# A change to a kernel

A Trainium2 kernel in raw Bass. Each change is traced through the code before it is run; then its result is given, and at the end why.

## The inputs

From the reference program:

~~~python
kernel_name = 'mk_audio_tower_d2_tok_audfeat512_r4_ba1c73'
~~~

The reference program's inputs, by name, type and shape:

~~~text
x: float32 [32, 750, 64]
L0_tok_W: float32 [1024, 128]
L0_tok_b: float32 [128]
L0_tok_gamma: float32 [128]
L0_tok_beta: float32 [128]
L0_attn_A_log: float32 [128, 16]
L0_attn_ln_gamma: float32 [128]
L0_attn_ln_beta: float32 [128]
L0_attn_delta_W: float32 [128, 1]
L0_attn_delta_b: float32 [1]
L0_attn_B_W: float32 [128, 2048]
L0_attn_B_b: float32 [2048]
L0_attn_C_W: float32 [128, 2048]
L0_attn_C_b: float32 [2048]
L0_attn_D_W: float32 [128, 128]
L0_attn_D_b: float32 [128]
L0_attn_D_scale: float32 [128]
L0_attn_key_W: float32 [128, 64]
L0_attn_key_b: float32 [64]
L0_attn_recall_W: float32 [64, 128]
L0_attn_recall_b: float32 [128]
L0_attn_gate_W: float32 [128, 1]
L0_attn_gate_b: float32 [1]
L0_attn_M: float32 [64, 64]
L0_ffn_w_gating: float32 [128, 6]
L0_ffn_gamma: float32 [128]
L0_ffn_w1: float32 [6, 128, 512]
L0_ffn_w2: float32 [6, 512, 128]
L1_attn_qkv_w: float32 [384, 128]
L1_attn_qkv_b: float32 [384]
L1_attn_rpb: float32 [16, 13]
L1_attn_proj_w: float32 [128, 128]
L1_attn_proj_b: float32 [128]
L1_ffn_router_w: float32 [11, 128]
L1_ffn_W1: float32 [6, 128, 341]
L1_ffn_b1: float32 [6, 341]
L1_ffn_W2: float32 [6, 341, 128]
L1_ffn_b2: float32 [6, 128]
~~~

## The kernel

This version passes the check below. Parts that the changes do not touch are left out, as marked.

~~~python
import math
from contextlib import ExitStack
import concourse.bass as bass
from concourse import mybir
def audio_tower(nc, t, out):
    f32 = mybir.dt.float32
    f32r = mybir.dt.float32r
    ALU = mybir.AluOpType
    ACT = mybir.ActivationFunctionType
    AX = mybir.AxisListType.X
    B, L, D = out.shape
    CB = 4
    NCH = B // CB
    NP = NCH // 2
    CT = CB * L
    TOK = B * L
    G = L + 1
    NS = 16
    NE = 6
    HID = 512
    HT = HID // D
    FF = 341
    FT = 3
    FR = FF - 2 * D
    K = 7
    HEADS = 16
    OH = K * HEADS
# ... lines 28 to 45 left out
    with ctx:
        def sb(name, shape, dt=f32):
            return ctx.enter_context(nc.sbuf_tensor("s_" + name, shape, dt))
        def sem(name):
            return ctx.enter_context(nc.semaphore(name))
        xfm = sb("xfm", [128, TOK])
        xnfm = sb("xnfm", [128, TOK])
        H = sb("H", [L, B, D])
        cols = sb("cols", [128, NCOL])
        rows = sb("rows", [128, 4, D])
        ident = sb("ident", [128, 128])
        wprep = sb("wprep", [128, 6, 128])
        w_D = sb("w_D", [128, 128])
        w_mem = sb("w_mem", [128, 128])
        MR = sb("MR", [64, 128])
        keyb = sb("keyb", [64, 1])
        unused = sb("unused", [128, 2])
        mem_b = sb("mem_b", [128, 1])
        stat = sb("stat", [L, 2, CB, 6])
        mv = sb("mv", [L, 2, CB, 2])
        rstd = sb("rstd", [L, 2, CB])
# ... lines 67 to 73 stand in the diff
        A_half = sb("A_half", [128, NS])
        A_neg = sb("A_neg", [128, NS])
        A_c = sb("A_c", [128, NS])
        gate = sb("gate", [L, B])
        slot = sb("slot", [L, B], mybir.dt.uint32)
        R_COLS = 10 * TOK + 1
        R = sb("R", [128, R_COLS])
        psum = ctx.enter_context(nc.psum_tensor("psum", [128, 8, 512], f32))
        x_sorted = nc.dram_tensor("x_sorted", (NTILE * TS, D), f32, kind="Internal").ap()
# ... lines 83 to 86 left out
        def take(*shape, parts=128):
            n = 1
            for s in shape:
                n *= s
            view = R[0:parts, taken[0]:taken[0] + n]
            taken[0] += n
            assert taken[0] <= R_COLS
            if len(shape) > 1:
                ax = "abcd"[:len(shape)]
                view = view.rearrange("p (" + " ".join(ax) + ") -> p " + " ".join(ax),
                                      **{x: s for x, s in zip(ax, shape)})
            return view
        def bank(b, parts=128, n=CT):
            return psum[0:parts, b, 0:n]
        def bank_tm(b):
            return psum[0:L, b, 0:CB * D].rearrange("p (j d) -> p j d", j=CB)
# ... lines 103 to 111 left out
        def wait_apart(eng, s, value):
            eng.wait_ge(s, value)
            eng.sem_inc(apart, 1)
# ... lines 115 to 133 left out
        def fm(tile, c):
            return tile[:, bass.ds(c * CT, CT)]
        def seqs(tile, c):
            return tile[:, bass.ds(c * CB, CB), :]
        def col(name, k=0):
            return cols[:, at[name] + k:at[name] + k + 1]
        class Norm:
            def __init__(self, tag, n):
# ... lines 142 to 147 left out
                self.xT_free = sem(tag + "_xT_free")
        def norm_stats(dve, nm, step, src, u):
# ... lines 150 to 154 left out
            ins.then_inc(nm.var_ready, 1)
        def norm_pool(pool, nm, step, u, c, ready, two):
# ... lines 157 to 159 left out
            if two:
# ... lines 161 to 164 left out
                step.add(pool.tensor_tensor(pa[:, u, :], pa[:, u, :], mv[:, u, :, 1], ALU.mult))
                step.wait(True)
                step.add(pool.tensor_scalar(pa[:, u, :], pa[:, u, :], 1.0, EPS, ALU.mult, ALU.add))
                step.wait()
                wait_apart(pool, nm.xs1_ready, c + 1)
                last = pool.tensor_tensor(rstd2[:, u, :], pa[:, u, :], mhalf[:, :], ALU.pow)
            last.then_inc(ready, 1)
        def norm_apply(dve, nm, u, c, two=False):
            dve.wait_ge(nm.xT_ready, nm.n * (c + 1))
# ... lines 174 to 180 stand in the diff
            wait_apart(act, nm.xs_ready, c + 1)
# ... lines 182 to 191 stand in the diff
                if w:
                    pe.wait_ge(nm.xs1_ready, c + 3)
                else:
                    pe.wait_ge(nm.xs_ready, c + 1)
# ... lines 196 to 208 stand in the diff
                    ins = act.activation(fm(xnfm, c), bank(b), ACT.Identity, scale=scale, bias=bias)
                ins.then_inc(nm.xT_free, 1)
        fresh()
        w_emb = take(4, 2, D)
# ... lines 213 to 218 stand in the diff
        nA0 = sem("a_var0_ready"), sem("a_rstd0_ready")
        xg_ready = [sem("xg_ready0"), sem("xg_ready1")]
        y_mm = sem("y_mm")
        y_fm_ready = sem("y_fm_ready")
        yT_ready = sem("yT_ready")
        yT_free = sem("yT_free")
        fresh()
        bufB = take(2, TOK)
        bufC = take(2, TOK)
        th = take(2, TOK)
        ea = take(TOK)
# ... lines 230 to 237 stand in the diff
        part = sb("part", [128, 2, NH])
        mean = sb("mean", [128, 2])
        skip_b = sb("skip_b", [128, 1])
        delta_mm, delta_act, delta_read = sem("delta_mm"), sem("delta_act"), sem("delta_read")
        wBC_ready = [sem("wBC_ready0"), sem("wBC_ready1")]
        bc_mm = sem("bc_mm")
        bc_free = sem("bc_free")
        C_ready = sem("C_ready")
        th_ready, ea_ready, ra_ready = sem("th_ready"), sem("ea_ready"), sem("ra_ready")
# ... lines 247 to 252 left out
        Y = xnfm
        sig = take(2, CT)
        cF = take(2, CT)
        lgx = take(2, CT)
# ... lines 257 to 273 left out
        prio = sb("prio", [128, 16])
# ... lines 275 to 278 left out
        before = take(L, parts=L)
# ... lines 280 to 289 left out
        tile_e = sb("tile_e", [L, NTILE], mybir.dt.int32)
# ... lines 291 to 313 left out
        taken[0] = R_COLS - B * D
        OG = take(B, D, parts=L)
        assert d_end <= R_COLS - B * D
        fresh()
        w_qkv = take(3, D)
        w_proj = take(D)
        sel = take(K, OH)
        spread = take(K, D, parts=OH)
        rpb_w = take(OH, parts=K)
# ... lines 323 to 329 stand in the diff
        pv_t = take(2, CT)
        mx = take(2, CB, HEADS, parts=L)
        sm = take(2, CB, HEADS, parts=L)
        qb = take(1)
        nE = Norm("e", 1)
        wE_ready, qb_ready = sem("wE_ready"), sem("qb_ready")
        qkv_mm, qkv_ready = sem("qkv_mm"), sem("qkv_ready")
        prod_r, S_mm, S_ready = sem("at_prod"), sem("S_mm"), sem("S_ready")
        ST_ready, sub_done, exp_done, P_ready = sem("ST_ready"), sem("sub_done"), sem("exp_done"), sem("P_ready")
# ... lines 339 to 341 left out
        v1 = take(NE, FF)
# ... lines 343 to 348 left out
        fh = take(3, FT, CT)
        facc = take(CT)
        ftmp = take(2, CT)
        fo = take(2, CB, D, parts=L)
        srep = take(CB)
        z = take(8, 16, parts=CB)
        zs = take(8, parts=CB)
        euler = take(NPART, parts=CB)
        bias_added = sem("bias_added")
        wcT = take(CB, parts=NPART)
        ew = take(NE, CB)
        ewT = take(CB, parts=NE)
        bb = take(CB)
# ... lines 362 to 367 stand in the diff
        pv_add = sem("pv_add")
        facc_add = sem("facc_add")
        f_mm, f_free = sem("f_mm"), sem("f_free")
        fo_mm, fo_free = sem("fo_mm"), sem("fo_free")
        fT_ready, out_ready = sem("fT_ready"), sem("out_ready")
        out_done = [sem("out_done0"), sem("out_done1")]
        FFN = ([(1, e, j) for e in (0, 1, 2) for j in range(FT)]
               + [(2, e, j) for e in (0, 1) for j in range(FT)]
               + [(1, 3, j) for j in range(FT)] + [(2, 2, j) for j in range(FT)]
# ... lines 377 to 381 left out
        def _(sp):
# ... lines 383 to 386 left out
            sp.dma_start(ident[:, :], t["ident"]).then_inc(wload, 16)
# ... lines 388 to 395 left out
            with sp.Fori(1, NP) as i:
                for u in range(2):
                    sp.wait_ge(y_mm, i * 2 + u + 1)
                    sp.dma_start(xg[:, u], t["xg"][bass.ds(i * 2 + u, 1)].rearrange("a p j n -> (a p) j n"))\
                        .then_inc(xg_ready[u], 16)
            with sp.Fori(0, NS // 2) as i:
                for u in range(2):
                    sp.wait_ge(w_split, i * 2 + u + 1)
                    sp.dma_start(wBC[:, u], t["wBC"][bass.ds(i * 2 + u, 1)].rearrange("a p w d -> (a p) w d"))\
# ... lines 405 to 408 left out
            for dst, name in ((before, "before"), (thr, "thr"), (tile_no, "tile_no"), (rest, "rest")):
                sp.dma_start(dst, t[name]).then_inc(w12_ready, 16)
            sp.wait_ge(scat_done, 16 * B)
            with sp.Fori(0, NTILE // 2) as i:
                for u in range(2):
                    sp.wait_ge(xT_mm, i * 2 + u + 1)
                    sp.dma_start(xt[:, u], x_sorted[bass.ds((i * 2 + u) * TS, TS)]).then_inc(xt_ready[u], 16)
            sp.wait_ge(stage_done, 4 * 4)
            for dst, name in ((w_qkv, "w_qkv"), (w_proj, "w_proj"), (sel, "sel"), (spread, "spread"),
                              (rpb_w, "rpb_w"), (posc, "posc")):
                sp.dma_start(dst, t[name]).then_inc(wE_ready, 16)
            for dst, name in ((v1, "v1"), (v2, "v2"), (v2b, "v2b"), (b1b, "b1b"), (b2, "b2"), (pw, "pw"),
                              (pwb, "pwb")):
                sp.dma_start(dst, t[name]).then_inc(wF_ready, 16)
            with sp.Fori(0, NP) as i:
                for u in range(2):
                    sp.wait_ge(out_ready, i * 2 + u + 1)
                    sp.dma_start(out[bass.ds((i * 2 + u) * CB, CB)].rearrange("b l d -> l b d"), fo[:, u])\
# ... lines 427 to 430 left out
        def _(pool):
# ... lines 432 to 446 left out
            def split_x(i):
                for u in range(2):
                    c = i * 2 + u
                    wait_apart(pool, nA.xT_free, 2 + 2 * c + 2)
                    pool.tensor_tensor(fm(xn_lo, c), fm(xnfm, c), fm(xn_hi, c).bitcast(f32), ALU.subtract)\
# ... lines 452 to 467 left out
            def split_weights(i):
                for u in range(2):
# ... lines 470 to 472 left out
                    pool.tensor_copy(w_hi[:, u], wBC[:, u]).then_inc(w_hi_ready, 1)
                    pool.wait_ge(w_hi_ready, n + 1)
                    pool.tensor_tensor(w_lo[:, u], wBC[:, u], w_hi[:, u].bitcast(f32), ALU.subtract)\
# ... lines 476 to 487 left out
            for b in range(B):
                pool.indirect_dma_start(x_sorted, bass.IndirectOffsetOnAxis(ap=slot[:, b:b + 1], axis=0),
                                        XN[:, b, :], None).then_inc(scat_done, 16)
            with pool.Fori(0, NTILE // 2) as i:
                for u in range(2):
                    wait_apart(pool, ot_ready, i * 2 + u + 3)
                    pool.dma_start(y_sorted[bass.ds((i * 2 + u) * TS, TS)], ot[:, u]).then_inc(ot_stored[u], 16)
# ... lines 495 to 497 left out
            def gather(c):
                if c >= 2:
                    pool.wait_ge(og_ready[c % 2], 16 * CB * (c // 2))
                for b in range(c * CB, (c + 1) * CB):
                    pool.indirect_dma_start(OG[:, b, :], None, y_sorted,
                                            bass.IndirectOffsetOnAxis(ap=slot[:, b:b + 1], axis=0))\
# ... lines 504 to 507 left out
            def add_experts(f, lo, hi, first_wait=None):
                for layer, e, j in FFN[lo:hi]:
                    if (layer, j) == (2, FT - 1):
                        if e == 0 and first_wait is not None:
# ... lines 512 to 520 left out
            def pool_chunk(c, u, att=True, ffn=True, out=True, nxt=True, gathers=()):
                f = c - 1
                if ffn:
                    pool.wait_ge(rt_max, f + 1)
                    pool.tensor_tensor(z[:, 1, 0:NPART], euler, z[:, 0, 0:NPART], ALU.pow).then_inc(rt_exp, 1)
                if att:
                    wait_apart(pool, nE.xs_ready, c + 1)
                    h = seqs(H, c)
# ... lines 529 to 531 left out
                if ffn:
                    add_experts(f, 0, 17, c - 1 if out else None)
                if att and nxt:
                    rstd_e(c + 1, 1 - u)
                if att:
                    for o in range(1, K):
                        wait_apart(pool, pb_free, c * K + o + 1)
                        pool.tensor_tensor(pv[:, u], pv[:, u], pv_t[:, o % 2], ALU.add).then_inc(pv_add, 1)
                        if ffn:
                            add_experts(f, 16 + o, 17 + o)
                        if o < K - 1:
                            wait_apart(pool, pv_add, c * (K - 1) + o)
                    if ffn:
                        add_experts(f, 23, 27)
                    wait_apart(pool, nF.var_ready, c + 1)
# ... lines 547 to 552 stand in the diff
            gather(2)
            gather(3)
            pool_chunk(0, 0, ffn=False, out=False, gathers=(4, 5))
            before_1 = step.n
            pool_chunk(1, 1, out=False, gathers=(6, 7))
            for i in step.loop(NP - 2, 2 * (step.n - before_1)):
                for u in range(2):
                    pool_chunk(i * 2 + 2 + u, u)
            pool_chunk(NCH - 2, 0)
            pool_chunk(NCH - 1, 1, nxt=False)
            pool_chunk(NCH, 0, att=False)
            stage_end(pool, 5)
        @block.scalar
        def _(act):
# ... lines 567 to 569 left out
            act.sem_inc(nA.xT_free, 2)
            act.sem_inc(C_ready, 2)
            def load_table(func, k):
                act.activation(unused[:, k:k + 1], ident[:, 0:1], func)
            def bias_copy(i):
                for u in range(2):
                    act.wait_ge(y_mm, i * 2 + u + 3)
                    act.wait_ge(yT_ready, i * 2 + u + 1)
                    act.activation(y_fm[:, u], bank(u), ACT.Identity, bias=col("tok_b"), scale=1.0)\
                        .then_inc(y_fm_ready, 1)
            def norms_fm(i):
                for u in range(2):
                    norm_second(act, nA, u, i * 2 + u)
                for u in range(2):
                    norm_copies(act, nA, u, i * 2 + u, (4, 5), col("ln_gamma"), col("ln_beta"), hi=xn_hi)
# ... lines 585 to 593 left out
            act.activation(dl[:, 1:1 + TOK], dl[:, 1:1 + TOK], ACT.Ln, bias=1.0, scale=1.0).then_inc(delta_act, 1)
            stage_end(act, 1)
            act.sem_inc(bc_free, 2)
            def decays(i):
                for u in range(2):
                    n = i * 2 + u
                    wait_apart(act, th_free, n + 1)
                    act.activation(th[:, u], dl[:, 1:1 + TOK], ACT.Tanh, scale=A_half[:, bass.ds(n, 1)])\
                        .then_inc(th_ready, 1)
                    wait_apart(act, ea_free, n + 1)
                    act.activation(ea, dl[:, 1:1 + TOK], ACT.Exp, scale=A_neg[:, bass.ds(n, 1)])\
                        .then_inc(ea_ready, 1)
                    wait_apart(act, ra_free, n + 1)
                    act.activation(ra[:, u], dl[:, 0:TOK], ACT.Exp, scale=A_pos[:, bass.ds(n, 1)])\
                        .then_inc(ra_ready, 1)
            def half(tile, u, h):
                return tile[:, u, h * HB * CT:(h + 1) * HB * CT].rearrange("p (s n) -> p s n", s=HB)
            def silus(i):
                for u in range(2):
                    n = i * 2 + u
                    act.wait_ge(B_free, n + 1)
                    for h in range(NH):
                        wait_apart(act, bc_mm, n * 2 * NH + h + 1)
                        act.activation(half(bufB, u, h), psum[:, h * HB:(h + 1) * HB, 0:CT], ACT.Silu,
                                       bias=cols[:, bass.ds(n + at["B_b"], 1)], scale=1.0,
# ... lines 619 to 621 left out
                    for h in range(NH):
                        wait_apart(act, bc_mm, n * 2 * NH + NH + h + 1)
                        act.activation(half(bufC, u, h), psum[:, h * HB:(h + 1) * HB, 0:CT], ACT.Silu,
                                       bias=cols[:, bass.ds(n + at["C_b"], 1)], scale=1.0).then_inc(bc_free, 1)
# ... lines 626 to 632 left out
            act.sem_inc(nC.xT_free, 2)
            def gates(i):
                for u in range(2):
                    act.wait_ge(hm_mm, i * 2 + u + 1)
                    act.wait_ge(hm_free, i * 2 + u + 1)
                    act.activation(sig[:, u], bank(2 + u), ACT.Sigmoid, bias=col("gate_b"), scale=1.0)\
                        .then_inc(sig_ready, 1)
            def logits_in(i):
                for u in range(2):
                    norm_second(act, nC, u, i * 2 + u, XN)
                for u in range(2):
                    act.wait_ge(lg_mm, i * 2 + u + 1)
                    norm_copies(act, nC, u, i * 2 + u, (6, 7), dst=lgx)
# ... lines 646 to 658 left out
            def gelu(t, u):
                act.wait_ge(hT_mm, t + 1)
                act.wait_ge(h_mm, t + 3)
                act.activation(hid[:, u], psum[:, 2 + u, 0:HID], ACT.Gelu).then_inc(hid_ready, 1)
            def rows_out(t, u, stored=None):
                if stored is not None:
                    act.wait_ge(ot_stored[u], stored)
                act.wait_ge(o_mm, t + 3)
                act.activation(ot[:, u], psum[:, 6 + u, 0:D], ACT.Copy).then_inc(ot_ready, 1)
# ... lines 668 to 679 left out
            act.sem_inc(nE.xT_free, 2)
            act.mul(qb, col("qkv_b"), SCALE).then_inc(qb_ready, 1)
            act.wait_ge(qb_ready, 1)
            norm_copies(act, nE, 0, 0, (7, 7))
            act.sem_inc(nF.xT_free, 2)
            act.sem_inc(f_free, 2)
            def gelus(f, lo, hi):
                for layer, e, j in FFN[lo:hi]:
                    if layer == 1:
                        kk = D if j < 2 else FR
                        if j == 0:
                            act.wait_ge(fo_mm, f * NE + e + 1)
                        wait_apart(act, f_mm, (f * NE + e) * FT + j + 1)
                        act.activation(fh[0:kk, e % 3, j], bank(j % 2 if e % 2 == 0 else (j + 1) % 2, kk), ACT.Gelu,
                                       bias=col("b1", 2 * e + j) if j < 2 else b1b[:, e:e + 1], scale=1.0)\
                            .then_inc(f_free, 1)
            def act_chunk(c, u, att=True, ffn=True, nxt=True):
                f = c - 1
                if att:
                    for k, b in enumerate((6, 7, 3)):
                        act.wait_ge(qkv_mm, c * 3 + k + 1)
                        act.activation(qkv[:, u, k], bank(b), ACT.Identity,
                                       bias=qb if k == 0 else col("qkv_b", k),
# ... lines 703 to 711 stand in the diff
                    if ffn:
                        load_table(ACT.Gelu, 1)
                if ffn:
                    gelus(f, 9, 17)
                if att:
                    act.wait_ge(PT_ready, c + 1)
                    act.activation(P_fm[:, u], bank(3, OH), ACT.Copy).then_inc(P_fm_ready, 1)
                if ffn:
                    gelus(f, 17, NF)
# ... lines 721 to 729 stand in the diff
                    act_chunk(i * 2 + u, u)
            act_chunk(NCH - 2, 0)
            act_chunk(NCH - 1, 1, nxt=False)
            act_chunk(NCH, 0, att=False)
            stage_end(act, 5)
        @block.vector
        def _(dve):
            step = Tally(dve, dve_step)
            dve.wait_ge(wload, N_PREP)
# ... lines 739 to 748 left out
            step.add(dve.tensor_scalar(A_half[:, :], A_inj[:, :], 0.5, None, ALU.mult))
            step.add(dve.tensor_scalar(A_neg[:, :], A_inj[:, :], -1.0, None, ALU.mult))
            step.add(dve.reciprocal(A_c[:, :], A_inj[:, :]))
            step.wait()
            step.add(dve.tensor_scalar(A_c[:, :], A_c[:, :], 0.5, None, ALU.mult))
            dve.wait_ge(prep_mm, 1)
            dve.tensor_copy(MR[:, :], psum[0:64, 7, 0:D]).then_inc(prep_cp, 1)
            dve.wait_ge(prep_mm, 2)
            step.add(dve.tensor_copy(w_mem[:, :], psum[:, 7, 0:D]))
# ... lines 758 to 764 stand in the diff
                    for j in range(CB):
                        step.add(dve.bn_stats(stat[:, u, j, :], src[:, j, :]))
                    step.wait(True)
                    for j in range(CB):
                        ins = dve.bn_aggr(mv[:, u, j, :], stat[:, u, j, :])
                    ins.then_inc(nA0[0], 1)
                for u in range(2):
                    c = i * 2 + u
                    src = bank_tm(2 + u)
                    dve.wait_ge(nA0[1], c + 1)
                    for j in range(CB):
                        ins = dve.tensor_scalar(yn[:, u, j, :], src[:, j, :], mv[:, u, j, 0:1], rstd[:, u, j:j + 1],
                                                ALU.subtract, ALU.mult)
                    ins.then_inc(yT_free, 1)
                    dve.wait_ge(yT_free, 2 + c + 1)
                    step.add(dve.tensor_tensor(yn[:, u], yn[:, u], row(0), ALU.mult))
                    step.wait()
                    step.add(dve.tensor_tensor(seqs(H, c), yn[:, u], row(1), ALU.add))
                    step.wait(True)
                    norm_stats(dve, nA, step, seqs(H, c), u)
# ... lines 785 to 790 stand in the diff
                    dve.wait_ge(delta_mm, c + 1)
                    dve.tensor_scalar(dl[:, bass.ds(c * CT + 1, CT)], bank(6 + u), col("delta_b"), 0.0, ALU.add, ALU.min)\
                        .then_inc(delta_read, 1)
            dve.memset(dl[:, 0:1], 0.0)
# ... lines 795 to 802 stand in the diff
            stage_end(dve, 1)
            dve.sem_inc(th_free, 2)
            dve.sem_inc(ea_free, 1)
            dve.sem_inc(ra_free, 2)
            dve.sem_inc(B_free, 2)
            for i in step.loop(NS // 2, 2 * 5):
                for u in range(2):
                    n = i * 2 + u
                    dve.wait_ge(th_ready, n + 1)
# ... lines 812 to 817 left out
                for u in range(2):
# ... lines 819 to 824 left out
                    dve.scalar_tensor_tensor(bufB[:, u], bufB[:, u], mean[:, u:u + 1], th[:, u],
                                             ALU.subtract, ALU.mult).then_inc(th_free, 1)
# ... lines 827 to 830 left out
                    step.add(dve.scalar_tensor_tensor(bufC[:, u], bufB[:, u], A_c[:, bass.ds(n, 1)], bufC[:, u],
# ... lines 832 to 836 left out
            for h in range(NH):
                dve.wait_ge(skip_mm, h + 1)
                y3 = Y[:, h * HB * CT:(h + 1) * HB * CT].rearrange("p (s n) -> p s n", s=HB)
                dve.scalar_tensor_tensor(y3, psum[:, h * HB:(h + 1) * HB, 0:CT], skip_b[:, 0:1], y3, ALU.add, ALU.add)
# ... lines 841 to 844 left out
            def memory_read(i):
                for u in range(2):
# ... lines 847 to 849 left out
                    step.add(dve.scalar_tensor_tensor(cF[:, u], bank(u), mem_b[:, 0:1], sig[:, u], ALU.add, ALU.mult))
                    step.wait()
                    dve.sem_inc(hm_free, 1)
                    dve.tensor_tensor(cF[:, u], cF[:, u], fm(Y, c), ALU.add).then_inc(cF_ready, 1)
            def onto_stream(i):
                for u in range(2):
                    c = i * 2 + u
                    dve.wait_ge(cT_ready, c + 3)
                    step.add(dve.tensor_tensor(seqs(H, c), bank_tm(4 + u), seqs(H, c), ALU.add))
                    step.wait()
                    dve.sem_inc(cT_free, 1)
                    norm_stats(dve, nC, step, seqs(H, c), u)
# ... lines 862 to 865 left out
            def logits_tm(i):
                for u in range(2):
                    c = i * 2 + u
                    dve.wait_ge(lg_mm, c + 3)
                    dve.tensor_copy(lg[:, bass.ds(c * CB, CB), :],
                                    psum[0:L, 6 + u, LG0:LG0 + CB * NE].rearrange("p (j e) -> p j e", j=CB))\
# ... lines 872 to 890 left out
            dve.tensor_tensor(lg, lg, per_e(r1), ALU.subtract).then_inc(rt_a, 1)
# ... lines 892 to 901 left out
            tt(cand, ex, cand, ALU.subtract)
# ... lines 903 to 924 left out
            n_all = psum[0:L, 1, 0:NE]
# ... lines 926 to 931 left out
            tt(start, start, n_tiles, ALU.subtract)
            step.add(dve.scalar_tensor_tensor(base, start, float(TS), psum[0:L, 0, 0:NE], ALU.mult, ALU.add))
# ... lines 934 to 944 left out
            def tile_in(t, u):
                dve.wait_ge(h_mm, t + 1)
                dve.wait_ge(xT_mm, t + 3)
                dve.tensor_scalar(xeT[:, u], psum[:, u, 0:TS], col("ffn_gamma"), None, ALU.mult).then_inc(xeT_ready, 1)
            def hidden_copy(t, u):
                dve.wait_ge(o_mm, t + 1)
                dve.wait_ge(hT_mm, t + 3)
                dve.tensor_copy(hidT[:, u].rearrange("p j t -> p (j t)"), psum[:, 4 + u, 0:HID]).then_inc(hidT_ready, 1)
# ... lines 953 to 961 left out
            def first_experts(c, u):
                dve.wait_ge(og_ready[u], 8 * CB * (c - u) + 16 * CB)
                g = gate[:, bass.ds(c * CB, CB)].rearrange("p (j o) -> p j o", o=1).to_broadcast([L, CB, D])
                step.add(dve.tensor_tensor(seqs(OG, c), seqs(OG, c), g, ALU.mult))
                step.wait()
                step.add(dve.tensor_tensor(seqs(H, c), seqs(H, c), seqs(OG, c), ALU.add))
                step.wait(True)
                norm_stats(dve, nE, step, seqs(H, c), u)
# ... lines 970 to 990 left out
            def ts(o, a, x, y, p, q=None):
                if q is None:
# ... lines 993 to 1005 left out
            def weigh_experts(f, lo, hi):
                for layer, e, j in FFN[lo:hi]:
                    if (layer, j) == (2, FT - 1):
# ... lines 1009 to 1011 left out
                        dve.tensor_tensor(ftmp[:, e % 2].rearrange("p (j l) -> p j l", j=CB),
                                          bank((2, 4)[e % 2]).rearrange("p (j l) -> p j l", j=CB), w, ALU.mult)\
                            .then_inc(fo_free, 1)
            def store_chunk(g, u, turn):
                dve.wait_ge(fT_ready, g + 1)
                dve.wait_ge(out_done[u], 16 * (turn + 1))
                dve.tensor_tensor(fo[:, u], bank_tm(6), seqs(H, g), ALU.add).then_inc(out_ready, 1)
            def dve_chunk(c, u, turn, att=True, ffn=True, out=True, nxt=True):
                f = c - 1
                if ffn:
                    dve.wait_ge(lgt_mm, f + 1)
                    ts(zz[0], psum[0:CB, 5, 448:448 + NPART], 1.0 / L, None, ALU.mult)
                    red(s1[0], zz[0], ALU.max)
                    dve.tensor_scalar(zz[0], zz[0], s1[0], None, ALU.subtract).then_inc(rt_max, 1)
                if att:
                    dve.wait_ge(qkv_ready, c * 3 + 3)
                    q3, k3 = (qkv[:, u, k].rearrange("p (j l) -> p j l", j=CB) for k in (0, 1))
                    p4 = prod.rearrange("p o (j l) -> p o j l", j=CB)
                    for lo, w0 in ((0, 0), (E1, L - K)):
                        dve.tensor_tensor(
                            p4[:, :, :, lo:lo + E0],
                            q3[:, :, lo:lo + E0].rearrange("p (o j) l -> p o j l", o=1).to_broadcast([D, K, CB, E0]),
                            k3[:, :, w0:w0 + K].rearrange("p j (o l) -> p o j l", l=1).to_broadcast([D, K, CB, E0]),
                            ALU.mult)
# ... lines 1036 to 1041 stand in the diff
                    step.add(dve.reciprocal(s1[1], s1[1]))
                    step.wait()
                    ts(zz[1], zz[1], s1[1], None, ALU.mult)
                    first_largest(zz[1], s1[2], zz[2])
                    step.add(dve.scalar_tensor_tensor(zz[3], zz[2], -2.0, zz[1], ALU.mult, ALU.add))
                    step.wait()
                    first_largest(zz[3], s1[3], zz[4])
                    step.add(dve.tensor_tensor(zz[2], zz[2], zz[4], ALU.add))
                    tt(s1[4], s1[2], s1[3], ALU.add)
# ... lines 1051 to 1055 left out
                if att:
                    s4 = psum[0:L, 5, 0:CB * OH].rearrange("p (j o h) -> p j h o", j=CB, o=K)
# ... lines 1058 to 1061 left out
                    dve.tensor_tensor(p4, s4, per_head(mx[:, u]), ALU.subtract).then_inc(sub_done, 1)
                if ffn:
                    dve.wait_ge(wcT_mm, f + 1)
                    dve.tensor_copy(wcT, psum[0:NPART, 5, 460:460 + CB]).then_inc(wcT_ready, 1)
                if att:
# ... lines 1067 to 1072 left out
                if ffn:
                    dve.wait_ge(ew_mm, f + 1)
                    step.add(dve.tensor_copy(ewT, psum[0:NE, 5, 488:488 + CB]))
                    step.add(dve.tensor_copy(ew, psum[:, 5, 464:464 + NE * CB].rearrange("p (e b) -> p e b", e=NE)))
# ... lines 1077 to 1081 left out
                    dve.tensor_copy(bb, psum[:, 5, 492:492 + CB]).then_inc(ew_ready, 1)
                    dve.wait_ge(ew_ready, f + 1)
                    weigh_experts(f, 0, 17)
                if att and nxt:
                    first_experts(c + 1, 1 - u)
                if att:
                    for o in range(K):
# ... lines 1089 to 1092 left out
                        for dst, a, b in windowed(u, o, bank(6 + o % 2), 2, dst_t):
                            ins = dve.tensor_tensor(dst, a, b, ALU.mult)
                        ins.then_inc(pb_free, 1)
                        if ffn:
                            weigh_experts(f, 17 + o, 18 + o)
                    if ffn:
# ... lines 1099 to 1101 left out
                    step.add(dve.tensor_tensor(seqs(H, c), bank_tm(3), seqs(H, c), ALU.add))
                    step.wait(True)
                    norm_stats(dve, nF, step, seqs(H, c), u)
                    if nxt:
                        normed_e(c + 1, 1 - u)
                    dve.wait_ge(nF.rstd_ready, c + 1)
                    norm_apply(dve, nF, u, c)
                if ffn:
                    weigh_experts(f, 27 if att else 17, NF)
                if att:
                    dve.wait_ge(nF.xT_free, c + 3)
                    dve.tensor_reduce(srep, fm(xnfm, c).rearrange("p (b l) -> p b l", b=CB), AX, ALU.add)\
# ... lines 1114 to 1116 left out
            dve_chunk(0, 0, 0, ffn=False, out=False)
# ... lines 1118 to 1124 left out
            dve_chunk(NCH, 0, NP, att=False)
# ... lines 1126 to 1128 left out
        def _(pe):
# ... lines 1130 to 1133 left out
            def embed(i):
                for u in range(2):
# ... lines 1136 to 1139 left out
                    for n in range(8):
                        j, h = n // 2, n % 2
                        ins = pe.matmul(bank(u).rearrange("p (b l) -> p b l", b=CB), w_emb[:, j, h, :],
                                        x4[:, j, :, h:h + L], start=(n == 0), stop=(n == 7))
                    ins.then_inc(y_mm, 1)
            def to_tm(i):
                for u in range(2):
# ... lines 1147 to 1149 left out
                    for j in range(CB):
                        ins = pe.transpose(bank_tm(2 + u)[:, j, :], y_fm[:, u, j * L:(j + 1) * L], ident[:, :])
                    ins.then_inc(yT_ready, 1)
            def to_fm(nm, i, banks):
                for u in range(2):
                    norm_transposes(pe, nm, u, i * 2 + u, banks)
            def delta(i):
                for u in range(2):
                    c = i * 2 + u
                    pe.wait_ge(nA.xT_free, 2 + 2 * c + 2)
                    pe.wait_ge(delta_read, c + 1)
                    pe.matmul(bank(6 + u), wprep[:, 1, :], fm(xnfm, c), start=True, stop=True).then_inc(delta_mm, 1)
# ... lines 1162 to 1166 left out
            pe.matmul(psum[0:64, 7, 0:D], wprep[0:64, 4, 0:64], wprep[0:64, 5, :], start=True, stop=True)\
                .then_inc(prep_mm, 1)
            pe.wait_ge(prep_cp, 1)
            pe.matmul(psum[:, 7, 0:D], wprep[0:64, 3, :], MR[:, :], start=True, stop=True)
            pe.matmul(psum[:, 7, D:D + 1], MR[:, :], keyb[:, :], start=True, stop=True).then_inc(prep_mm, 1)
# ... lines 1172 to 1180 left out
            def states(i):
                for u in range(2):
                    n = i * 2 + u
                    pe.wait_ge(w_split, 2 + n + 1)
                    for k in range(2):
                        for h in range(NH):
                            pe.wait_ge(bc_free, n * 2 * NH + k * NH + h + 1)
                            for c in range(h * HB, (h + 1) * HB):
                                a, b = c * CT, (c + 1) * CT
                                pe.matmul(bank(c), w_hi[:, u, k, :], xn_lo[:, a:b], start=True, stop=False)
                                pe.matmul(bank(c), w_lo[:, u, k, :], xn_hi[:, a:b], start=False, stop=False)
                                ins = pe.matmul(bank(c), w_hi[:, u, k, :], xn_hi[:, a:b], start=False, stop=True)
# ... lines 1193 to 1196 left out
            for c in range(NCH):
                pe.matmul(bank(c), w_D[:, :], xfm[:, c * CT:(c + 1) * CT], start=True, stop=False)
            for u in range(2):
                pe.wait_ge(prod_ready, NS - 1 + u)
                for c in range(NCH):
                    ins = pe.matmul(bank(c), ident[:, :], bufC[:, u, c * CT:(c + 1) * CT], start=False, stop=(u == 1))
# ... lines 1203 to 1207 left out
            def read_memory(i):
                for u in range(2):
                    c = i * 2 + u
                    pe.wait_ge(hm_free, c + 1)
                    pe.matmul(bank(u), w_mem[:, :], fm(Y, c), start=True, stop=True)
                    pe.matmul(bank(2 + u), wprep[:, 2, :], fm(Y, c), start=True, stop=True).then_inc(hm_mm, 1)
            def memory_tm(i):
                for u in range(2):
# ... lines 1216 to 1218 left out
                    for j in range(CB):
                        ins = pe.transpose(bank_tm(4 + u)[:, j, :], cF[:, u, j * L:(j + 1) * L], ident[:, :])
                    ins.then_inc(cT_ready, 1)
            def logits(i):
                for u in range(2):
                    c = i * 2 + u
                    pe.wait_ge(nC.xT_free, 2 + c + 1)
                    pe.wait_ge(lg_free, c + 1)
                    for j in range(CB):
                        ins = pe.matmul(psum[0:L, 6 + u, LG0 + j * NE:LG0 + (j + 1) * NE],
# ... lines 1229 to 1246 left out
            pe.matmul(psum[0:L, 0, 0:NE], before, row_n, start=True, stop=True)
            pe.matmul(psum[0:L, 1, 0:NE], ones, row_n, start=True, stop=True).then_inc(cnt_mm, 1)
            def tile_in(t, u):
                pe.wait_ge(xt_ready[u], 8 * (t - u) + 16)
                pe.transpose(psum[:, u, 0:TS], xt[:, u], ident[:, :]).then_inc(xT_mm, 1)
            e_new = [pe.alloc_register("e_new0"), pe.alloc_register("e_new1")]
            e_old = [pe.alloc_register("e_old0"), pe.alloc_register("e_old1")]
            def next_expert(t, u, keep=True):
                if keep:
                    pe.reg_mov(e_old[u], e_new[u])
                pe.reg_load(e_new[u], tile_e[0:1, bass.ds(t, 1)])
            def expert(reg):
                return pe.snap(reg, min_val=0, max_val=NE - 1)
            def layer1(t, u, e):
                pe.wait_ge(xeT_ready, t + 1)
                pe.wait_ge(hid_ready, t + 1)
                pe.matmul(psum[:, 2 + u, 0:HID], xeT[:, u], w1[:, bass.ds(e, 1), :].rearrange("p a h -> p (a h)"),
                          start=True, stop=True).then_inc(h_mm, 1)
            def turn(t, u):
                pe.wait_ge(hid_ready, t + 3)
                for j in range(HT):
                    ins = pe.transpose(psum[:, 4 + u, j * TS:(j + 1) * TS], hid[:, u, j * D:(j + 1) * D], ident[:, :])
                ins.then_inc(hT_mm, 1)
            def layer2(t, u, e):
                pe.wait_ge(hidT_ready, t + 1)
                pe.wait_ge(ot_ready, t + 1)
                for j in range(HT):
                    ins = pe.matmul(psum[:, 6 + u, 0:D], hidT[:, u, j], w2[:, bass.ds(e, 1), j].rearrange("p a d -> p (a d)"),
# ... lines 1275 to 1301 left out
            layer2(NTILE - 2, 0, expert(e_new[0]))
            layer2(NTILE - 1, 1, expert(e_new[1]))
            stage_end(pe, 4)
            pe.sem_inc(nE.xT_ready, 2)
            norm_transposes(pe, nE, 0, 0, (7, 7))
            pe.wait_ge(wE_ready, 6 * 16)
            pe.sem_inc(nF.xT_ready, 2)
            pe.sem_inc(fo_mm, 3)
            def ffn(f, lo, hi):
# ... lines 1311 to 1319 stand in the diff
                            pe.wait_ge(f_free, 2 + (f * NE + e) * FT + FT)
                        w = v2[:, e, j, :] if j < 2 else v2b[:, e, :]
                        ins = pe.matmul(bank((2, 4)[e % 2]), w, fh[0:kk, e % 3, j], start=(j == 0), stop=(j == FT - 1))
                        if j == FT - 1:
                            ins.then_inc(fo_mm, 1)
            def result_tm(g):
                pe.wait_ge(facc_add, g * NE + NE + 2)
                for j in range(CB):
                    ins = pe.transpose(bank_tm(6)[:, j, :], facc[:, j * L:(j + 1) * L], ident[:, :])
                ins.then_inc(fT_ready, 1)
            def pe_chunk(c, u, att=True, ffn_=True, out=True, nxt=True):
                f = c - 1
                if att:
                    pe.wait_ge(nE.xT_free, c + 3)
                    for k, b in enumerate((6, 7, 3)):
                        pe.matmul(bank(b), w_qkv[:, k, :], fm(xfm, c), start=True, stop=True).then_inc(qkv_mm, 1)
                if ffn_:
                    pe.wait_ge(srep_ready, f + 1)
                    pe.matmul(psum[0:CB, 5, 448:448 + NPART], srep, smallw[:, NE:NE + NPART], start=True, stop=True)\
                        .then_inc(lgt_mm, 1)
                    ffn(f, 0, 2)
                for o in range(K):
                    if att:
                        pe.wait_ge(prod_r, c * K + o + 1)
                        pe.matmul(bank(3, OH), sel[:, o, :], prod[:, o], start=(o == 0), stop=False)
                    if ffn_:
                        ffn(f, 2 + o, 3 + o)
                if att:
                    pe.matmul(bank(3, OH), rpb_w, posc, start=False, stop=True).then_inc(S_mm, 1)
                if out:
                    result_tm(c - 2)
                if ffn_:
                    wait_apart(pe, wc_ready, f + 1)
                    pe.transpose(psum[0:NPART, 5, 460:460 + CB], z[:, 5, 0:NPART], ident[0:CB, 0:CB]).then_inc(wcT_mm, 1)
                    ffn(f, 9, 11)
# ... lines 1355 to 1361 stand in the diff
                    ffn(f, 11, 14)
                    pe.wait_ge(wcT_ready, f + 1)
                    for e in range(NE):
                        pe.matmul(psum[:, 5, 464 + e * CB:464 + (e + 1) * CB], pwb[:, e, :], wcT, start=True, stop=True)
                    pe.matmul(psum[0:NE, 5, 488:488 + CB], pw, wcT, start=True, stop=True).then_inc(ew_mm, 1)
                    ffn(f, 14, 16)
                    pe.wait_ge(ewT_ready, f + 1)
                    pe.matmul(psum[:, 5, 492:492 + CB], b2, ewT, start=True, stop=True).then_inc(bb_mm, 1)
                    ffn(f, 16, 17)
                if att:
                    pe.wait_ge(P_ready, c + 1)
                    for j in range(CB):
                        ins = pe.transpose(psum[0:OH, 3, j * L:(j + 1) * L], P_tm[:, u, j], ident[0:L, 0:L])
                    ins.then_inc(PT_ready, 1)
                if ffn_:
                    ffn(f, 17, 19)
                if att:
                    pe.wait_ge(P_fm_ready, c + 1)
                    for o in range(K):
# ... lines 1381 to 1384 left out
                        pe.matmul(bank(6 + o % 2), spread[:, o, :], P_fm[:, u], start=True, stop=True).then_inc(pb_mm, 1)
                        if ffn_:
                            ffn(f, 19 + o, 20 + o)
                    if ffn_:
                        ffn(f, 26, 28)
# ... lines 1390 to 1393 left out
                    ins.then_inc(proj_mm, 1)
                    if ffn_:
                        ffn(f, 28, 32)
                    if nxt:
                        norm_transposes(pe, nE, 1 - u, c + 1, (7, 7))
                    if ffn_:
                        ffn(f, 32, NF)
                    norm_transposes(pe, nF, u, c, (5, 5))
                elif ffn_:
# ... lines 1403 to 1408 stand in the diff
                    pe_chunk(i * 2 + u, u)
            pe_chunk(NCH - 2, 0)
            pe_chunk(NCH - 1, 1, nxt=False)
            pe_chunk(NCH, 0, att=False)
            pe.wait_ge(out_ready, NCH - 1)
            result_tm(NCH - 1)
            stage_end(pe, 5)
def kernel(**inp):
    import numpy as np
# ... lines 1418 to 1420 left out
    B, S, C = a["x"].shape
    L = (S - 16) // 8 + 1
    G, D, CB, NS, NE, K, HEADS = L + 1, 128, 4, 16, 6, 7, 16
# ... lines 1424 to 1442 left out
    t["ident"] = np.eye(128, dtype=f)
# ... lines 1444 to 1451 left out
    TOK = B * L
# ... lines 1453 to 1478 left out
    t["v1"] = c_(v.transpose(1, 0, 2))
# ... lines 1480 to 1483 left out
    parts = [(6,), (5, 1), (4, 2), (4, 1, 1), (3, 3), (3, 2, 1), (3, 1, 1, 1), (2, 2, 2), (2, 2, 1, 1),
             (2, 1, 1, 1, 1), (1, 1, 1, 1, 1, 1)]
# ... lines 1486 to 1498 left out
~~~

## The check

Each version is built for the chip and then run in the instruction-level simulator with its race detector on. The run must end, and the outputs must be finite and agree with the reference within bounds. A version can fail by a data race, a semaphore race, a deadlock, NaN or inf, wrong values, a read of memory that it has not written, or a refusal by the build. The simulator fills memory that was never written with NaN and refuses most reads of bytes that still belong to an earlier tile.

## Change 1, to the kernel above

~~~diff
--- before.py
+++ after.py
@@ -67,7 +67,7 @@
         rstd2 = sb("rstd2", [L, 2, CB])
         pa = sb("pa", [L, 2, CB])
         mhalf = sb("mhalf", [L, CB])
-        xs = sb("xs", [L, 2, 2, CB, D])
+        xs = sb("xs", [L, 2, CB, D])
         smallw = sb("smallw", [128, 32])
         A_pos = sb("A_pos", [128, NS])
         A_inj = sb("A_inj", [128, NS])
@@ -174,7 +174,7 @@
             if two:
                 dve.wait_ge(nm.xs1_ready, c + 1)
             for j in range(CB):
-                ins = dve.tensor_scalar(xs[:, u, 0, j, :], H[:, bass.ds(c * CB + j, 1), :].rearrange("p a d -> p (a d)"),
+                ins = dve.tensor_scalar(xs[:, u, j, :], H[:, bass.ds(c * CB + j, 1), :].rearrange("p a d -> p (a d)"),
                                         mv[:, u, j, 0:1], rstd[:, u, j:j + 1], ALU.subtract, ALU.mult)
             ins.then_inc(nm.xs_ready, 1)
         def norm_second(act, nm, u, c, keep=None):
@@ -182,10 +182,10 @@
             if keep is None:
                 wait_apart(act, nm.xT_ready, nm.n * (c + 1))
             for j in range(CB):
-                dst = xs[:, u, 1, j, :]
+                dst = xs1[:, u, j, :]
                 if keep is not None:
                     dst = keep[:, bass.ds(c * CB + j, 1), :].rearrange("p a d -> p (a d)")
-                ins = act.activation(dst, xs[:, u, 0, j, :], ACT.Identity, scale=rstd2[:, u, j:j + 1], bias=0.0)
+                ins = act.activation(dst, xs[:, u, j, :], ACT.Identity, scale=rstd2[:, u, j:j + 1], bias=0.0)
             ins.then_inc(nm.xs1_ready, 1)
         def norm_transposes(pe, nm, u, c, banks):
             for w in range(nm.n):
@@ -196,13 +196,15 @@
                 pe.wait_ge(nm.xT_free, nm.n * c + w + 1)
                 b = banks[w if nm.n == 2 else u]
                 for j in range(CB):
-                    ins = pe.transpose(psum[:, b, j * L:(j + 1) * L], xs[:, u, w, j, :], ident[0:L, 0:L])
+                    ins = pe.transpose(psum[:, b, j * L:(j + 1) * L], (xs1 if w else xs)[:, u, j, :], ident[0:L, 0:L])
                 ins.then_inc(nm.xT_ready, 1)
         def norm_copies(act, nm, u, c, banks, scale=None, bias=None, dst=xfm, hi=None):
             for w in range(nm.n):
                 wait_apart(act, nm.xT_ready, 2 * nm.n + nm.n * c + w + 1)
                 b = banks[w if nm.n == 2 else u]
                 if w == 0:
+                    if hi is not None:
+                        act.activation(fm(hi, c), bank(b), ACT.Copy)
                     ins = act.activation(dst[:, u] if dst is lgx else fm(dst, c), bank(b), ACT.Copy)
                 else:
                     act.activation(fm(hi, c), bank(b), ACT.Identity, scale=scale, bias=bias)
@@ -213,6 +215,7 @@
         xg = take(2, 4, CB * G)
         y_fm = take(2, CT)
         yn = take(2, CB, D, parts=L)
+        xs1 = take(2, CB, D, parts=L)
         zeros = take(NTILE * D)
         zeros_ready, fill_done = sem("zeros_ready"), sem("fill_done")
         nA = Norm("a", 2)
@@ -230,8 +233,10 @@
         ra = take(2, TOK)
         dl = take(1 + TOK)
         wBC = sb("wBC", [128, 2, 2, D])
-        w_hi = sb("w_hi", [128, 2, 2, D], f32r)
-        w_lo = sb("w_lo", [128, 2, 2, D], f32r)
+        split_hi = sb("split_hi", [128, NE * FF], f32r)
+        split_lo = sb("split_lo", [128, NE * FF], f32r)
+        w_hi, w_lo = (x[:, 0:4 * D].rearrange("p (u k d) -> p u k d", u=2, k=2) for x in (split_hi, split_lo))
+        v1_hi, v1_lo = (x[:, :].rearrange("p (e f) -> p e f", e=NE) for x in (split_hi, split_lo))
         xn_hi = sb("xn_hi", [128, TOK], f32r)
         xn_lo = sb("xn_lo", [128, TOK], f32r)
         w_hi_ready, w_split, x_split = sem("w_hi_ready"), sem("w_split"), sem("x_split")
@@ -323,7 +328,7 @@
         posc = take(CT, parts=K)
         qkv = take(2, 3, CT)
         prod = take(K, CT)
-        S_fm = take(2, CT, parts=OH)
+        S_fm = take(CT, parts=OH)
         P_tm = take(2, CB, OH, parts=L)
         P_fm = take(2, CT, parts=OH)
         pv = take(2, CT)
@@ -362,6 +367,7 @@
         assert taken[0] <= R_COLS - B * D
         nF = Norm("f", 1)
         wF_ready = sem("wF_ready")
+        v1_hi_ready, v1_split, xf_split = sem("v1_hi_ready"), sem("v1_split"), sem("xf_split")
         srep_ready, lgt_mm, rt_max, rt_exp = sem("srep_ready"), sem("lgt_mm"), sem("rt_max"), sem("rt_exp")
         wc_ready, wcT_mm, wcT_ready = sem("wc_ready"), sem("wcT_mm"), sem("wcT_ready")
         ew_mm, ewT_ready, bb_mm, ew_ready = sem("ew_mm"), sem("ewT_ready"), sem("bb_mm"), sem("ew_ready")
@@ -547,6 +553,10 @@
                     norm_pool(pool, nF, step, u, c, nF.rstd_ready, False)
                 if ffn:
                     add_experts(f, 27 if att else 17, NF)
+                if att:
+                    wait_apart(pool, nF.xT_free, c + 3)
+                    pool.tensor_tensor(fm(xn_lo, c), fm(xnfm, c), fm(xn_hi, c).bitcast(f32), ALU.subtract)\
+                        .then_inc(xf_split, 1)
             gather(0)
             gather(1)
             rstd_e(0, 0)
@@ -703,9 +713,12 @@
                                        scale=SCALE if k == 0 else 1.0).then_inc(qkv_ready, 1)
                 if ffn:
                     gelus(f, 0, 9)
+                else:
+                    act.wait_ge(wF_ready, 7 * 16)
+                    act.activation(v1_hi[:, :, :], v1, ACT.Copy).then_inc(v1_hi_ready, 1)
                 if att:
                     act.wait_ge(S_mm, c + 1)
-                    act.activation(S_fm[:, u], bank(3, OH), ACT.Copy).then_inc(S_ready, 1)
+                    act.activation(S_fm, bank(3, OH), ACT.Copy).then_inc(S_ready, 1)
                     load_table(ACT.Exp, 0)
                     act.wait_ge(sub_done, c + 1)
                     act.activation(P_tm[:, u], P_tm[:, u], ACT.Exp).then_inc(exp_done, 1)
@@ -721,9 +734,8 @@
                 if att and nxt:
                     norm_copies(act, nE, 1 - u, c + 1, (7, 7))
                 if att:
-                    norm_copies(act, nF, u, c, (5, 5), dst=xnfm)
+                    norm_copies(act, nF, u, c, (5, 5), dst=xnfm, hi=xn_hi)
             act_chunk(0, 0, ffn=False)
-            act.wait_ge(wF_ready, 7 * 16)
             act_chunk(1, 1)
             with act.Fori(1, NP - 1) as i:
                 for u in range(2):
@@ -758,7 +770,7 @@
             dve.tensor_tensor(mem_b[:, :], psum[:, 7, D:D + 1], col("recall_b"), ALU.add).then_inc(prep_read, 1)
             def row(k):
                 return rows[0:L, k:k + 1, :].to_broadcast([L, CB, D])
-            def stage_a(i):
+            def stage_a(i, delta_of=None):
                 for u in range(2):
                     dve.wait_ge(yT_ready, i * 2 + u + 3)
                     src = bank_tm(2 + u)
@@ -785,6 +797,8 @@
                 for u in range(2):
                     dve.wait_ge(nA.rstd_ready, i * 2 + u + 1)
                     norm_apply(dve, nA, u, i * 2 + u, True)
+                    if u == 0 and delta_of is not None:
+                        delta_arg(delta_of)
             def delta_arg(i):
                 for u in range(2):
                     c = i * 2 + u
@@ -795,8 +809,7 @@
             before_0 = step.n
             stage_a(0)
             for i in step.loop(NP - 1, step.n - before_0):
-                stage_a(i + 1)
-                delta_arg(i)
+                stage_a(i + 1, i)
             delta_arg(NP - 1)
             dve.wait_ge(delta_act, 2)
             step.add(dve.tensor_scalar(dl[:, 1:1 + TOK], dl[:, 1:1 + TOK], 0.5, None, ALU.min))
@@ -1036,6 +1049,9 @@
                     for o in range(K):
                         dve.tensor_tensor(p4[:, o, :, E0:E1], q3[:, :, E0:E1], k3[:, :, o:o + E1 - E0], ALU.mult)\
                             .then_inc(prod_r, 1)
+                if not ffn:
+                    dve.wait_ge(v1_hi_ready, 1)
+                    dve.tensor_tensor(v1_lo[:, :, :], v1, v1_hi[:, :, :].bitcast(f32), ALU.subtract).then_inc(v1_split, 1)
                 if ffn:
                     dve.wait_ge(rt_exp, f + 1)
                     red(s1[1], zz[1], ALU.add)
@@ -1311,9 +1327,14 @@
                 for layer, e, j in FFN[lo:hi]:
                     kk = D if j < 2 else FR
                     if layer == 1:
+                        if (e, j) == (0, 0):
+                            pe.wait_ge(xf_split, f + 1)
                         pe.wait_ge(f_free, (f * NE + e) * FT + j + 1)
-                        pe.matmul(bank(j % 2 if e % 2 == 0 else (j + 1) % 2, kk), v1[:, e, j * D:j * D + kk],
-                                  fm(xnfm, f), start=True, stop=True).then_inc(f_mm, 1)
+                        o = bank(j % 2 if e % 2 == 0 else (j + 1) % 2, kk)
+                        w_hi_, w_lo_ = v1_hi[:, e, j * D:j * D + kk], v1_lo[:, e, j * D:j * D + kk]
+                        pe.matmul(o, w_hi_, fm(xn_lo, f), start=True, stop=False)
+                        pe.matmul(o, w_lo_, fm(xn_hi, f), start=False, stop=False)
+                        pe.matmul(o, w_hi_, fm(xn_hi, f), start=False, stop=True).then_inc(f_mm, 1)
                     else:
                         if j == 0:
                             pe.wait_ge(fo_free, f * NE + e + 1)
@@ -1355,7 +1376,7 @@
                 if att:
                     pe.wait_ge(S_ready, c + 1)
                     for j in range(CB):
-                        ins = pe.transpose(psum[0:L, 5, j * OH:(j + 1) * OH], S_fm[:, u, j * L:(j + 1) * L],
+                        ins = pe.transpose(psum[0:L, 5, j * OH:(j + 1) * OH], S_fm[:, j * L:(j + 1) * L],
                                            ident[0:OH, 0:OH])
                     ins.then_inc(ST_ready, 1)
                 if ffn_:
@@ -1403,6 +1424,7 @@
                     ffn(f, 19, NF)
             pe_chunk(0, 0, ffn_=False, out=False)
             pe.wait_ge(wF_ready, 7 * 16)
+            pe.wait_ge(v1_split, 1)
             pe_chunk(1, 1, out=False)
             with pe.Fori(1, NP - 1) as i:
                 for u in range(2):
~~~

### Trace

1. Hunks in order.
- `xs` loses its w axis: [L,2,CB,D]. `norm_apply` and `norm_second` are reindexed, and the second copy goes to `xs1`.
- `norm_transposes` picks `xs1` or `xs`. `norm_copies` gains a write of `hi` at w == 0.
- `xs1` is taken from R before `zeros`.
- `split_hi` and `split_lo` [128, NE*FF] f32r replace `w_hi` and `w_lo`, which become views; `v1_hi` and `v1_lo` view the same bytes.
- `S_fm` becomes single.
- New semaphores: `v1_hi_ready`, `v1_split`, `xf_split`.
- Pool subtracts into `xn_lo` per chunk. ACT writes `v1_hi` in chunk 0 and `xn_hi` for nF. `wF_ready` moves on ACT.
- DVE calls `delta_arg` inside `stage_a` and writes `v1_lo`.
- PE layer 1 becomes three f32r matmuls, with waits on `xf_split` and `v1_split`.

2. Space. The constants fit L=63, B=32, CT=252, TOK=2016, NCH=8, NP=4. `xs` shrinks by 4096 bytes per partition. Each split buffer goes from 2048 to 6*341*4 = 8184, so the net growth is 12272-4096 = 8176 bytes. The visible buffers come to about 160 KB, with R at 80644; some allocations are left out. This is far from 208 KiB as far as it is printed. Stage E in R loses 252 columns, so its assert only relaxes.

3. Does `xs1` hit `dl`, which is written during stage A? bufB, bufC, th, ea and ra take 4032+4032+4032+2016+4032 = 18144, so `dl` occupies 18144..20160. Stage A holds 1024+2048+504+1024+1024 = 5624 columns plus `NTILE*D`, so an overlap would need about 98 tiles. With 2016 tokens and 128-row tiles, NTILE is in the low twenties. No overlap.

4. Who else uses `xs1`? nC passes `XN` as `keep`, so `norm_second` writes XN. nC has n = 1, as `pe.wait_ge(nC.xT_free, 2 + c + 1)` shows, so PE never takes w = 1 there. Only nA uses it. For nA, ACT waits `xT_ready` at 2*(c+1) before overwriting slot u, and PE waits `xs1_ready` before reading. This is the same protocol as with the old slot.

5. The `hi` write at w == 0 also fires for nA, where `hi=xn_hi` was already passed. ACT for chunk c writes fm(xn_hi,c) from bank 4, then xfm, then waits `xT_ready`, then writes fm(xn_hi,c) again from bank 5 with gamma and beta. The second write gives the final value. Pool reads after `2 + 2 * c + 2`, that is after both copies, so no reader sees the first value. Are the two ACT writes ordered? PE's w = 1 transposes wait `xT_free` at 2c+2, which excludes the w = 0 copy of c (2c+3), so no semaphore chain joins them. They are on one engine, with another activation and a wait between them. The Trainium skill's PSUM page calls the ScalarE queue strict FIFO. A write after write in queue order yields the right bytes, though how the detector counts it is not stated. This remains a small residual risk.

6. Weight views. `x[:, 0:4*D]` as (u,k,d) gives [128,2,2,128], so `w_hi[:, u]`, `.bitcast` and `w_hi[:, u, k, :]` still index. `v1_hi` is written in stage 5, after `states` on PE has passed its stage ends. ACT waits `wF_ready` 112 before reading v1; DVE waits `v1_hi_ready` 1, which carries v1's arrival; PE waits `v1_split` 1 before chunk 1. Each occurs once, because `ffn=False` is only in chunk 0. SP issues the wF loads behind `stage_done` only, so ACT's wait ends.

7. nF split. ACT writes xn_hi(c), then xnfm(c) with the increment of `nF.xT_free`. Pool waits c+3, matching the initial 2 plus c+1, and writes xn_lo(c). PE for f = c-1 waits `xf_split` f+1 at (e, j) = (0, 0). For c = 1 it needs 1, from pool_chunk(0); for c = 4 it needs 4; for c = 8, f = 7, it needs 8, from pool_chunk(7). The columns are per chunk, so nothing is overwritten.

8. Cycle in step 7? At the end of chunk c pool waits on ACT's nF copies, which need PE's nF transposes, which need DVE's `norm_apply`, which needs `nF.rstd_ready`. Pool produced that earlier in the same chunk. PE's `ffn` of f up to NF precedes those transposes and does not wait for this split; the split is awaited only in PE's next chunk. The loop closes without a cycle.

9. Single `S_fm`. ACT writes chunk c+1 after `S_mm`. In chunk c ACT has already waited `sub_done` c+1, which DVE issues on scores that PE transposed from S_fm and signalled by `ST_ready`. The old reads are complete before the overwrite.

10. `delta_arg` order. In loop trip i DVE now does `norm_apply` of chunk 2i+2, `delta_arg(i)`, then `norm_apply` of 2i+3. It waits `delta_mm` 2i+1 and 2i+2. Would PE issue `delta(i)` only after `to_fm(nA, i+1, …)`? If so, u = 1 of `to_fm` would wait for `xs_ready` that DVE holds back, and both would stop. PE's call order is in left-out lines 1172-1180. `delta(i)` itself needs only nA.xT_free for pair i and `delta_read` from pair i-1, so it can run before `to_fm(i+1)`. Nothing printed shows a cycle. The step tally per trip is unchanged, since `delta_arg` adds none; it is defined before the first call with a value.

11. Layer 1 operands. Both sides are f32r, written by ACT Copy and by DVE and Pool subtractions. The three matmuls go start, middle, stop into one bank, each output 252 columns. The j = 2 weights have FR = 85 columns, an odd width that `states` (128 columns) does not exercise; the Trainium skill does not state an f32r width rule. The moving and output widths stay 252, as in `states`. hi·lo + lo·hi + hi·hi drops only lo·lo, so the values stay near fp32.

12. Weighing. Every new read has a writer and a wait. What remains open is the unseen PE order around `delta` (step 10), the duplicate ACT write (step 5) and the 85-column weights (step 11), none shown to fail. The riskiest new access, PE's read of xn_lo and xn_hi, is closed by `pe.wait_ge(xf_split, f + 1)`. The forecast is that the version passes, with a hang in stage A as the main alternative.

Verdict before the run: it passes the check (chance of passing: 69 in 100).

### Result

The version failed with a data race.

~~~text
RaceCondition: Single-core race (core 0)
WRITE(s_xn_hi) without proper synchronization with prior op WRITE(s_xn_hi) which is Activation instruction #14, but this WRITE is only synchronized with Activation instructions through #9.
Prior Instruction I-1417 : ACT Activation out=[dt.float32r@s_xn_hi_set:R[Activation_tmp_1415][[2944, 128], [1, 368]]] in=[dt.float32@psum_set+2048:[[4096, 128], [1, 368]], 0, 1, 0] func=ActivationFunctionType.Copy 
Current Instruction I-1425 : ACT Activation out=[dt.float32r@s_xn_hi_set:R[Activation_tmp_1415][[2944, 128], [1, 368]]] in=[dt.float32@psum_set+2560:[[4096, 128], [1, 368]], dt.float32@s_cols_set+2:[[72, 128], [1, 1]], dt.float32@s_cols_set+1:[[72, 128], [1, 1]], 0] func=ActivationFunctionType.Identity 
~~~

## Trying a fix

Step 5 found this double write but judged it safe. I-1417, `ACT.Copy` from bank 4 (2048), is instruction #14; I-1425, `ACT.Identity` from bank 5 (2560), is synchronized only through #9. A two-pass `Norm` must write `hi` only at w == 1.

~~~diff
--- before.py
+++ after.py
@@ -204,5 +204,5 @@
                 b = banks[w if nm.n == 2 else u]
                 if w == 0:
-                    if hi is not None:
+                    if hi is not None and nm.n == 1:
                         act.activation(fm(hi, c), bank(b), ACT.Copy)
                     ins = act.activation(dst[:, u] if dst is lgx else fm(dst, c), bank(b), ACT.Copy)
~~~

For `nA`, n is 2, so the bank 4 copy into `xn_hi` disappears and the gamma and beta write stands alone, as before the change. For `nF`, n is 1, so its high part is still written before `xT_free`. No wait or count changes. What remains is what the race may have hidden: the order of `delta_arg` against the unseen PE order, and the 85-column f32r weights. A pass is more likely than not. Chance of passing: 76 in 100.

The patched version passed the check.

The run confirms that the guard removes the race and that no later fault was hidden, the stage A order and the 85-column weights included; the patched version was not run on a chip. The patch cures the fault and gives up nothing: the dropped `nA` value had no reader, and `nF` keeps its high part. Step 5 was not quite "judged it safe": it left "a small residual risk". No other printed caller needs mending.

## Why change 1 failed

The rule, from the message, is that a later ACT write to the same bytes must be synchronized with the earlier one, by a semaphore path or an explicit drain; queue order does not count. Before the change only the w == 1 branch wrote `hi`, so each chunk's range had one write in stage A.

The final bytes on a chip are unclear: the Trainium skill's PSUM page calls the ScalarE queue strict FIFO, but queue order alone is not shown to complete the earlier write first.

The trace in hindsight. Step 5 went wrong. It noted that "no semaphore chain joins them", then reduced the pair to "a small residual risk" because "A write after write in queue order yields the right bytes". FIFO issue was taken for completion. The printed code gave a hint: the passing kernel places same-engine waits, such as `act.wait_ge(qb_ready, 1)` after ACT's own write of `qb` (there before a read), and the added Copy has no `then_inc`. Step 12 then made a hang in stage A the main alternative; the patched version ran to its end without one.

Step 2 also assumed sizes that the message contradicts: it shows `xn_hi` chunks of 368 columns in a row of 2944, so CT = 368, TOK = 2944 and, with CB = 4, L = 92, NCH = 8; not 63, 252 and 2016. B = 32 and NP = 4 stand. `dl` then starts at 9*2944 = 26496, and stage A without `zeros` takes 1024+2976+736+1024+1024 = 6784 columns, so step 3's sums were wrong, though its finding of no overlap stands unless NTILE exceeds 154.

Step 2's "far from 208 KiB" was false. R is 117764 bytes per partition, and with `xfm`, `xnfm`, `xn_hi`, `xn_lo`, `H`, the split buffers, `xs`, `wprep`, `rows`, `wBC` and the four 128-column matrices the sum is 210932 of about 212,800 bytes. The 252 columns that steps 2 and 11 name are 368.

To carry over. When a shared helper gains a write under an optional argument, check every caller that already passes that argument; two writes to one range on ScalarE need a semaphore path or an explicit drain between them under this checker, queue order being no substitute.
